# A change to a kernel

A Trainium2 kernel in raw Bass for eight cores. Each change is traced through the code before it is run; then its result is given, and at the end why.

## The inputs

From the reference program:

~~~python
kernel_name = 'mk_seq_preln_d1_jaxref_2048_fac5c6'
def setup_inputs(seed: int = 0):
    np.random.seed(seed)
    _w = jnp.asarray
    def _L0_attn_setup():
        import jax, jax.numpy as jnp
        import numpy as np
        B, S, E, H, G = (2, 2048, 2048, 16, 4)
        D = E // H
        key = jax.random.key(seed)
        ks = jax.random.split(key, 7)
        scale = 1.0 / np.sqrt(E)
        x = jax.random.normal(ks[0], (B, S, E), dtype=jnp.float32)
        Wq = jax.random.normal(ks[1], (H, E, D), dtype=jnp.float32) * scale
        bq = jax.random.normal(ks[2], (H, D), dtype=jnp.float32) * 0.02
        Wk = jax.random.normal(ks[3], (G, E, D), dtype=jnp.float32) * scale
        bk = jax.random.normal(ks[4], (G, D), dtype=jnp.float32) * 0.02
        Wv = jax.random.normal(ks[5], (G, E, D), dtype=jnp.float32) * scale
        bv = jax.random.normal(ks[6], (G, D), dtype=jnp.float32) * 0.02
        return {'x': x, 'Wq': Wq, 'bq': bq, 'Wk': Wk, 'bk': bk, 'Wv': Wv, 'bv': bv}
    _L0_attn_in = _L0_attn_setup()
    def _L0_ffn_setup():
        import jax, jax.numpy as jnp
        import numpy as np
        EPS = 1e-08
        def rms_norm(x, eps=EPS):
            mean = jnp.mean(x, axis=-1, keepdims=True)
            var = jnp.var(x, axis=-1, keepdims=True)
            return (x - mean) / jnp.sqrt(var + eps)
        def activation_quant(x):
            s = 127.0 / jnp.max(jnp.abs(x), axis=-1, keepdims=True)
            return jnp.clip(jnp.round(s * x), -128, 127) / s
        def ternary_matmul(x, w):
            return jnp.matmul(x, jnp.sign(w).T)
        key = jax.random.key(seed)
        k0, k1, k2, k3 = jax.random.split(key, 4)
        B, S, D, H = (4, 2048, 2048, 8192)
        x = jax.random.normal(k0, (B, S, D), dtype=jnp.float32)
        W_g = jax.random.normal(k1, (H, D), dtype=jnp.float32) * 0.01
        W_u = jax.random.normal(k2, (H, D), dtype=jnp.float32) * 0.01
        W_d = jax.random.normal(k3, (D, H), dtype=jnp.float32) * 0.01
        return {'x': x, 'W_g': W_g, 'W_u': W_u, 'W_d': W_d}
    _L0_ffn_in = _L0_ffn_setup()
    _d = {
        "L0_attn_x": _L0_attn_in["x"],
        "L0_attn_Wq": _L0_attn_in["Wq"],
        "L0_attn_bq": _L0_attn_in["bq"],
        "L0_attn_Wk": _L0_attn_in["Wk"],
        "L0_attn_bk": _L0_attn_in["bk"],
        "L0_attn_Wv": _L0_attn_in["Wv"],
        "L0_attn_bv": _L0_attn_in["bv"],
        "L0_ffn_W_g": _L0_ffn_in["W_g"],
        "L0_ffn_W_u": _L0_ffn_in["W_u"],
        "L0_ffn_W_d": _L0_ffn_in["W_d"],
    }
    _x0 = _d["L0_attn_x"]
    _d["L0_attn_x"] = jax.random.normal(jax.random.fold_in(jax.random.key(seed), 1), (4, 4096, 2048), dtype=_x0.dtype)
    del _x0
    return _d
~~~

## The kernel

This version passes the check below.

~~~python
import numpy as np
import ml_dtypes
import concourse.bass as bass
import concourse.mybir as mybir
from concourse.bass_utils import run_bass_kernel_spmd
F32 = mybir.dt.float32
BF16 = mybir.dt.bfloat16
AX = mybir.AxisListType.X
AF = mybir.ActivationFunctionType
ALU = mybir.AluOpType
BF16NP = ml_dtypes.bfloat16
MAGIC = float(1.5 * 2 ** 23)
EXPC = 16.0
RSQ = float(1.0 / np.sqrt(128.0))
EPS1 = 1e-5
EPS2 = 1e-8
NT = 32
NO = 16
EC = 16
H = 16
G = 4
E = 2048
HT = 64
FH = 8192
NGRP = 2
GT = NO // NGRP
TOK = GT * 128
NQ = 4
DTILE = HT // 4
PERGRP = 2 * HT + NQ * DTILE
NW = NGRP * PERGRP
NSTG = 3
NSG = 4
NETB = 6
NSL = 7
def build_program():
    nc = bass.Bass("TRN2", target_bir_lowering=False, dynamic_dma_scratch_size=8192)
    SEM = nc.alloc_semaphore
    d_x = nc.dram_tensor("x_tiles", [NT, 128, E], F32, kind="ExternalInput").ap()
    d_wq = nc.dram_tensor("wq_in", [EC, 128, H * 128], F32, kind="ExternalInput").ap()
    d_wkv = nc.dram_tensor("wkv_in", [EC, 128, 2 * G * 128], F32, kind="ExternalInput").ap()
    d_bq = nc.dram_tensor("bqT", [128, H], F32, kind="ExternalInput").ap()
    d_bk = nc.dram_tensor("bkT", [128, G], F32, kind="ExternalInput").ap()
    d_bv = nc.dram_tensor("bv_bcast", [128, G * 128], F32, kind="ExternalInput").ap()
    d_wg = nc.dram_tensor("w_g", [HT, 128, E], F32, kind="ExternalInput").ap()
    d_wu = nc.dram_tensor("w_u", [HT, 128, E], F32, kind="ExternalInput").ap()
    d_wd = nc.dram_tensor("w_d", [NQ * DTILE, 128, E], F32, kind="ExternalInput").ap()
    d_mask = nc.dram_tensor("mask_tab", [128, 1024], BF16, kind="ExternalInput").ap()
    d_identb = nc.dram_tensor("identb", [128, 128], BF16, kind="ExternalInput").ap()
    d_cst = nc.dram_tensor("cst", [128, 8], F32, kind="ExternalInput").ap()
    d_xln = nc.dram_tensor("xln_scr", [NO, 128, E], BF16).ap()
    d_x1 = nc.dram_tensor("x1_scr", [NO, 128, E], F32).ap()
    d_xq = nc.dram_tensor("xq_scr", [NO, 128, E], BF16).ap()
    d_out = nc.dram_tensor("out", [NO, 128, E], F32, kind="ExternalOutput").ap()
    S0 = (nc.sbuf_base + 31) // 32 * 32
    at = [S0]
    def const(name, shape, dt, size):
        t = nc.alloc_sbuf_tensor_at(name, shape, dt, offset=at[0])
        at[0] += (size + 31) // 32 * 32
        return t
    identb = const("identb_sb", [128, 128], BF16, 256)
    bqT = const("bqT_sb", [128, H], F32, 64)
    bkT = const("bkT_sb", [128, G], F32, 16)
    cst = const("cst_sb", [128, 8], F32, 32)
    stats = const("stats", [128, 24], F32, 96)
    st = const("st", [128, 32], F32, 128)
    qstats = const("qstats", [128, 24], F32, 96)
    qs = const("qs", [128, 16], F32, 64)
    rden = const("rden", [128, 4], F32, 16)
    W = S0 + 1536
    K = W + 65536
    V = K + 32768
    P = V + NT * G * 129 * 2
    assert at[0] <= W and P + 88064 <= nc.sbuf_usable_end
    def SB(name, cols, dt, off):
        return nc.alloc_sbuf_tensor_at(name, [128, cols], dt, offset=off)
    Wq = SB("Wq", EC * H * 128, BF16, W)
    Kt = [SB(f"Kt{g}", NT * 128, BF16, K + 8192 * g) for g in range(G)]
    Vt = SB("Vt", NT * G * 129, BF16, V)
    Wkv = SB("Wkv", EC * 1024, BF16, P)
    xst = [SB(f"xst{i}", E, F32, P + 32768 + 8192 * i) for i in range(3)]
    xtm = [SB(f"xln_tm{i}", E, BF16, P + 57344 + 4096 * i) for i in range(2)]
    xfm = [SB(f"xln_fm{i}", 2 * E, BF16, P + 65536 + 8192 * i) for i in range(2)]
    bvb = SB("bvb", G * 128, F32, P + 81920)
    msk = SB("msk", 1024, BF16, P + 83968)
    Q = [SB(f"Q{i}", H * 128, BF16, P + 4096 * i) for i in range(2)]
    etb = [SB(f"etb{i}", 1024, BF16, P + 8192 + 2048 * i) for i in range(NETB)]
    zt = SB("zt", E, F32, P + 20480)
    xqt = SB("xq_tm", E, BF16, P + 28672)
    xr = [SB(f"xr{i}", E, F32, P + 32768 + 8192 * i) for i in range(2)]
    xqf = [SB(f"xqf{i}", E, BF16, P + 49152 + 4096 * i) for i in range(2)]
    xlo = [SB(f"xlo{i}", E, BF16, P + 57344 + 4096 * i) for i in range(2)]
    xqT = SB("xqT", GT * E, BF16, W)
    stg = [SB(f"stg{i}", E, F32, W + 32768 + 8192 * i) for i in range(NSTG)]
    sg_at = [W + 57344, W + 61440, P + 65536, P + 69632]
    sg = [SB(f"sg{i}", E, BF16, sg_at[i]) for i in range(NSG)]
    pT = SB("pT", HT * TOK, BF16, K)
    gsb = [SB(f"g_sb{i}", TOK, BF16, P + 73728 + 2048 * i) for i in range(2)]
    x1s = [SB(f"x1s{i}", 512, F32, P + 73728 + 2048 * i) for i in range(NSL)]
    Wkv3 = Wkv[:].rearrange("p (c n) -> p c n", c=EC)
    Wq3 = Wq[:].rearrange("p (c n) -> p c n", c=EC)
    Vt4 = Vt[:].rearrange("p (t g d) -> p t g d", t=NT, g=G)
    xqT3 = xqT[:].rearrange("p (t n) -> p t n", t=GT)
    psum0 = (nc.psum_base, nc.psum_top)
    PS = nc.alloc_psum_tensor
    xtr = [PS(f"xtr{i}", [128, E], BF16) for i in range(2)]
    kvp = [PS(f"kvp{i}", [128, 512], F32) for i in range(4)]
    nc.psum_base, nc.psum_top = psum0
    s2 = [PS(f"s2_{i}", [128, 1024], F32) for i in range(2)]
    o_ps = PS("o_ps", [128, 1024], F32)
    qb = [PS(f"qb{i}", [128, 512], F32) for i in range(2)]
    nc.psum_base, nc.psum_top = psum0
    gps, ups = [], []
    for i in range(2):
        gps.append(PS(f"g_ps{i}", [128, TOK], F32))
        ups.append(PS(f"u_ps{i}", [128, TOK], F32))
    nc.psum_base, nc.psum_top = psum0
    dps = [PS(f"d_ps{i}", [128, 512], F32) for i in range(8)]
    def o_head(h):
        c = 512 * (h // 2) + 129 * (h % 2)
        return o_ps[:, c:c + 128], o_ps[:, c:c + 129]
    den = o_ps[:].rearrange("p (b c) -> p b c", b=2)[:, :, 0:258].rearrange(
        "p b (h d) -> p b h d", d=129)[:, :, :, 128:129]
    units = []
    for j in range(NO):
        for g in range(G):
            for i, kp in enumerate([0, j] + list(range(1, j)) if j else [0]):
                units.append((j, g, i, kp))
    NU = len(units)
    def u0(j, g):
        return 2 * j * (j + 1) + g * (j + 1)
    def ud(j, g):
        return u0(j, g) + min(j, 1)
    fill = [("q", 0, g) for g in range(G)]
    for j in range(NO):
        for g in range(G):
            if j + 1 < NO:
                fill.append(("q", j + 1, g))
            if g < 2 and j >= 2:
                fill.append(("x", j - 2, g))
    fill += [("x", j, half) for j in (NO - 2, NO - 1) for half in range(2)]
    nth = {f: m for m, f in enumerate(fill)}
    NF = len(fill)
    pieces = [("v", t, 0) for t in range(4)] + [("k", j, g) for j in range(2) for g in range(G)]
    for j in range(2, NT // 2):
        pieces += [("v", 2 * j, 0), ("v", 2 * j + 1, 0)] + [("k", j, g) for g in range(G)]
    pidx = {p: m for m, p in enumerate(pieces)}
    def atoms(j, i):
        n = j + 1
        return [a for a in range(4) if a * n // 4 == i]
    c_in = SEM("consts_loaded")
    ones_ok = SEM("ones_set")
    wv_in = [SEM(f"wv{i}_loaded") for i in range(4)]
    wk_in = SEM("wk_loaded")
    wq_in = SEM("wq_loaded")
    x_in = [SEM(f"xst{i}_loaded") for i in range(3)]
    bn_ok = SEM("bn_stats_done")
    mv_ok = SEM("mean_var_done")
    sd_ok = SEM("std_done")
    rs_ok = SEM("rstd_done")
    nm_ok = SEM("negmr_done")
    norm_ok = SEM("xln_tm_done")
    xtr_ok = SEM("xtr_done")
    fm_ok = SEM("xln_fm_done")
    kvp_ok = SEM("kv_piece_done")
    vev_ok = SEM("v_evicted")
    kev_ok = SEM("k_evicted")
    xln_out = [SEM(f"xln_fm{i}_stored") for i in range(2)]
    xlo_in = [SEM(f"xlo{i}_loaded") for i in range(2)]
    xr_in = [SEM(f"xr{i}_loaded") for i in range(2)]
    fil_ok = SEM("fill_done")
    fev_ok = SEM("fill_evicted")
    s_ok = SEM("scores_done")
    exp_ok = SEM("exp_done")
    mk_ok = SEM("masked")
    pv_ok = SEM("pv_done")
    rd_ok = SEM("rden_done")
    x1a_ok = SEM("x1_first_bank_done")
    x1_ok = SEM("x1_done")
    x1_out = [SEM(f"xr{i}_stored") for i in range(2)]
    bn2_ok = SEM("bn2_stats_done")
    mv2_ok = SEM("mean_var2_done")
    pool_ok = SEM("pool_step_done")
    z_ok = SEM("z_done")
    am_ok = SEM("absmax_done")
    ram_ok = SEM("absmax_recip_done")
    sc_ok = SEM("quant_scales_done")
    rnd_ok = SEM("z_rounded")
    xqt_ok = SEM("xq_tm_done")
    xq_out = [SEM(f"xqf{i}_stored") for i in range(2)]
    xqT_in = SEM("xqT_loaded")
    w_in = [SEM(f"stg{i}_loaded") for i in range(NSTG)]
    sg_ok = SEM("weights_signed")
    tile_ok = SEM("weight_tile_used")
    si_ok = SEM("silu_done")
    p_ok = SEM("p_done")
    d_ok = SEM("down_bank_done")
    ev_ok = SEM("out_slice_done")
    sl_in = [SEM(f"x1s{i}_loaded") for i in range(NSL)]
    o_out = [SEM(f"x1s{i}_stored") for i in range(NSL)]
    def used(n):
        grp, i = n // PERGRP, n % PERGRP
        return (PERGRP - NQ) * grp + i + 1 - max(0, i - 2 * HT + 1) // DTILE
    def w_src(n):
        i = n % PERGRP
        if i < 2 * HT:
            return (d_wg, d_wu)[i % 2][i // 2]
        return d_wd[i - 2 * HT]
    with nc.Block() as block:
        @block.sync
        def _(y):
            y.dma_start(out=xst[0][:], in_=d_x[0]).then_inc(x_in[0], 16)
            for sb_t, src in ((identb, d_identb), (bqT, d_bq), (bkT, d_bk), (cst, d_cst),
                              (bvb, d_bv), (msk, d_mask)):
                y.dma_start(out=sb_t[:], in_=src).then_inc(c_in, 16)
            for t in range(1, 3):
                y.dma_start(out=xst[t][:], in_=d_x[t]).then_inc(x_in[t], 16)
            for t in range(NT):
                if t + 3 < NT:
                    y.wait_ge(norm_ok, t + 1)
                    y.dma_start(out=xst[t % 3][:], in_=d_x[t + 3]).then_inc(x_in[t % 3], 16)
                if t % 2 == 0:
                    j = t // 2
                    y.wait_ge(fm_ok, t + 1)
                    y.dma_start(out=d_xln[j], in_=xfm[j % 2][:, 0:E]).then_inc(xln_out[j % 2], 16)
            def load_xlo(j):
                y.wait_ge(xln_out[j % 2], 16 * (j // 2 + 1))
                y.dma_start(out=xlo[j % 2][:], in_=d_xln[j]).then_inc(xlo_in[j % 2], 16)
            def load_w(n):
                if n >= NSTG:
                    y.wait_ge(sg_ok, n - NSTG + 1)
                y.dma_start(out=stg[n % NSTG][:], in_=w_src(n)).then_inc(w_in[n % NSTG], 16)
            def store_xqf(j):
                y.wait_ge(fev_ok, nth["x", j, 1] + 1)
                y.dma_start(out=d_xq[j], in_=xqf[j % 2][:]).then_inc(xq_out[j % 2], 16)
            def load_xqT(grp):
                y.wait_ge(xq_out[0], 16 * GT // 2 * (grp + 1))
                y.wait_ge(xq_out[1], 16 * GT // 2 * (grp + 1))
                y.dma_start(out=xqT3, in_=d_xq[GT * grp:GT * grp + GT].transpose([1, 0, 2])
                            ).then_inc(xqT_in, 16)
            y.wait_ge(xtr_ok, NT)
            load_xlo(0)
            load_xlo(1)
            y.wait_ge(norm_ok, NT)
            for j in range(2):
                y.dma_start(out=xr[j][:], in_=d_x[2 * j]).then_inc(xr_in[j], 16)
            for j in range(NO):
                if j + 2 < NO:
                    y.wait_ge(fil_ok, nth["q", j, 3] + 1)
                    load_xlo(j + 2)
                if j >= 2:
                    store_xqf(j - 2)
                if j == NO - 1:
                    load_w(3)
                y.wait_ge(x1_ok, G * (j + 1))
                y.dma_start(out=d_x1[j], in_=xr[j % 2][:]).then_inc(x1_out[j % 2], 16)
                if j + 2 < NO:
                    y.wait_ge(x1_out[j % 2], 16 * (j // 2 + 1))
                    y.wait_ge(z_ok, j + 1)
                    y.dma_start(out=xr[j % 2][:], in_=d_x[2 * (j + 2)]).then_inc(xr_in[j % 2], 16)
                if j == NO - 2:
                    y.wait_ge(fil_ok, nth["q", NO - 1, 3] + 1)
                    for n in range(NSTG):
                        load_w(n)
                    load_xqT(0)
            store_xqf(NO - 2)
            for n in range(4, 7):
                load_w(n)
            store_xqf(NO - 1)
            for n in range(7, NW):
                if n == 2 * HT + 8:
                    y.wait_ge(tile_ok, 2 * HT)
                    load_xqT(1)
                load_w(n)
        @block.gpsimd
        def _(gp):
            wkv = d_wkv.rearrange("c p n -> p c n")
            for i in range(4):
                gp.dma_start(out=Wkv3[:, 4 * i:4 * i + 4, 512:1024],
                             in_=wkv[:, 4 * i:4 * i + 4, 512:1024]).then_inc(wv_in[i], 16)
            for i in range(4):
                gp.dma_start(out=Wkv3[:, 4 * i:4 * i + 4, 0:512],
                             in_=wkv[:, 4 * i:4 * i + 4, 0:512]).then_inc(wk_in, 16)
            gp.memset(Vt4[:, :, :, 128:129], 1.0).then_inc(ones_ok, 1)
            for c in range(EC):
                gp.wait_ge(fm_ok, 4 + 3 * c // 2)
                gp.dma_start(out=Wq3[:, c, :], in_=d_wq[c]).then_inc(wq_in, 16)
            gp.wait_ge(c_in, 16 * 6)
            for j in range(NO):
                k = 7 * j
                gp.wait_ge(mv2_ok, j + 1)
                gp.tensor_tensor(qs[:, 2:3], qs[:, 1:2], cst[:, 1:2], ALU.add).then_inc(pool_ok, 1)
                gp.wait_ge(pool_ok, k + 1)
                gp.tensor_tensor(qs[:, 3:4], qs[:, 2:3], cst[:, 0:1], ALU.pow).then_inc(pool_ok, 1)
                gp.wait_ge(pool_ok, k + 2)
                gp.tensor_tensor(qs[:, 4:5], qs[:, 3:4], qs[:, 3:4], ALU.mult).then_inc(pool_ok, 1)
                gp.wait_ge(pool_ok, k + 3)
                gp.tensor_tensor(qs[:, 5:6], qs[:, 4:5], qs[:, 1:2], ALU.mult).then_inc(pool_ok, 1)
                gp.wait_ge(pool_ok, k + 4)
                gp.tensor_tensor(qs[:, 6:7], qs[:, 5:6], cst[:, 2:3], ALU.add).then_inc(pool_ok, 1)
                gp.wait_ge(pool_ok, k + 5)
                gp.tensor_tensor(qs[:, 7:8], qs[:, 6:7], cst[:, 0:1], ALU.pow).then_inc(pool_ok, 1)
                gp.wait_ge(pool_ok, k + 6)
                gp.tensor_tensor(qs[:, 8:9], qs[:, 3:4], qs[:, 7:8], ALU.mult).then_inc(pool_ok, 1)
            def load_slice(s):
                if s >= NSL:
                    gp.wait_ge(o_out[s % NSL], 16 * (s // NSL))
                grp, q, t = s // 32, s // 8 % 4, s % 8
                if s % 32 < NSL and s % NSL < 2:
                    gp.wait_ge(p_ok, HT * (grp + 1))
                gp.dma_start(out=x1s[s % NSL][:], in_=d_x1[GT * grp + t][:, 512 * q:512 * q + 512]
                             ).then_inc(sl_in[s % NSL], 16)
            def store_slice(s):
                grp, q, t = s // 32, s // 8 % 4, s % 8
                gp.wait_ge(ev_ok, s + 1)
                gp.dma_start(out=d_out[GT * grp + t][:, 512 * q:512 * q + 512], in_=x1s[s % NSL][:]
                             ).then_inc(o_out[s % NSL], 16)
            gp.wait_ge(x1_out[0], 16 * NO // 2)
            gp.wait_ge(x1_out[1], 16 * NO // 2)
            gp.wait_ge(mk_ok, G * NO)
            NS = NGRP * NQ * 8
            for grp in range(NGRP):
                for s in range(32 * grp, 32 * grp + NSL):
                    load_slice(s)
                for s in range(32 * grp, 32 * grp + 32):
                    store_slice(s)
                    if s >= 32 * grp + 1 and s - 1 + NSL < 32 * grp + 32:
                        load_slice(s - 1 + NSL)
            for i in range(NSL):
                gp.wait_ge(o_out[i], 16 * len(range(i, NS, NSL)))
        @block.vector
        def _(v):
            def bn(t):
                v.wait_ge(x_in[t % 3], 16 * (t // 3 + 1))
                for c in range(4):
                    i = v.bn_stats(stats[:, 6 * c:6 * c + 6], xst[t % 3][:, 512 * c:512 * c + 512])
                i.then_inc(bn_ok, 1)
                v.wait_ge(bn_ok, t + 1)
                v.bn_aggr(st[:, 8 * (t % 4):8 * (t % 4) + 2], stats[:]).then_inc(mv_ok, 1)
            def rstd(t):
                b = 8 * (t % 4)
                v.wait_ge(sd_ok, t + 1)
                v.reciprocal(st[:, b + 3:b + 4], st[:, b + 2:b + 3]).then_inc(rs_ok, 1)
                v.wait_ge(rs_ok, t + 1)
                v.tensor_scalar(st[:, b + 4:b + 5], st[:, b:b + 1], st[:, b + 3:b + 4], -1.0,
                                ALU.mult, ALU.mult).then_inc(nm_ok, 1)
            def fm(t):
                v.wait_ge(xtr_ok, t + 1)
                if t >= 4:
                    v.wait_ge(kvp_ok, pidx["k", t // 2 - 2, G - 1] + 1)
                    if t % 2 == 0:
                        v.wait_ge(xln_out[t // 2 % 2], 16 * (t // 4))
                v.tensor_copy(xfm[t // 2 % 2][:, E * (t % 2):E * (t % 2) + E], xtr[t % 2][:]
                              ).then_inc(fm_ok, 1)
            def vev(t):
                idx = pidx["v", t, 0]
                v.wait_ge(kvp_ok, idx + 1)
                v.tensor_tensor(Vt4[:, t, :, 0:128],
                                kvp[idx % 4][:].rearrange("p (g d) -> p g d", g=G),
                                bvb[:].rearrange("p (g d) -> p g d", g=G), ALU.add
                                ).then_inc(vev_ok, 1)
            for j in range(-2, NT // 2):
                for h in range(2):
                    if j >= 0:
                        if j == 0 and h == 0:
                            v.wait_ge(c_in, 16 * 6)
                            v.wait_ge(ones_ok, 1)
                        if j != 1:
                            vev(2 * j + h)
                        elif h == 0:
                            vev(2)
                            vev(3)
                    if 2 * j + 4 + h < NT:
                        bn(2 * j + 4 + h)
                    if 0 <= 2 * j + 2 + h < NT:
                        fm(2 * j + 2 + h)
                    if 2 * j + 4 + h < NT:
                        rstd(2 * j + 4 + h)
            def q_evict(j, g):
                m = nth["q", j, g]
                v.wait_ge(fil_ok, m + 1)
                v.tensor_tensor(Q[j % 2][:, 512 * g:512 * g + 512].rearrange("p (h q) -> p h q", h=4),
                                qb[m % 2][:].rearrange("p (h q) -> p h q", h=4),
                                bqT[:, 4 * g:4 * g + 4].unsqueeze(2).broadcast_to([128, 4, 128]),
                                ALU.add).then_inc(fev_ok, 1)
            def xq_evict(j, half):
                m = nth["x", j, half]
                v.wait_ge(fil_ok, m + 1)
                if j >= 2 and half == 0:
                    v.wait_ge(xq_out[j % 2], 16 * (j // 2))
                v.tensor_copy(xqf[j % 2][:, 1024 * half:1024 * half + 1024],
                              qb[m % 2][:].bitcast(BF16)).then_inc(fev_ok, 1)
            def mask(j, g):
                v.wait_ge(exp_ok, ud(j, g) + 1)
                e = etb[ud(j, g) % NETB]
                v.tensor_tensor(e[:], e[:], msk[:], ALU.mult).then_inc(mk_ok, 1)
            def x1(j, g):
                v.wait_ge(pv_ok, u0(j, g) + j + 1)
                v.reciprocal(rden[:].rearrange("p (b h d) -> p b h d", b=2, d=1), den).then_inc(rd_ok, 1)
                v.wait_ge(rd_ok, G * j + g + 1)
                if g == 0:
                    v.wait_ge(xr_in[j % 2], 16 * (j // 2 + 1))
                for h in range(4):
                    cs = slice(512 * g + 128 * h, 512 * g + 128 * h + 128)
                    i = v.scalar_tensor_tensor(xr[j % 2][:, cs], o_head(h)[0], rden[:, h:h + 1],
                                               xr[j % 2][:, cs], ALU.mult, ALU.add)
                    if h == 1:
                        i.then_inc(x1a_ok, 1)
                i.then_inc(x1_ok, 1)
            def quant(j, piece):
                x = xr[j % 2]
                if piece == 0:
                    v.wait_ge(x1_ok, G * (j + 1))
                    for c in range(4):
                        i = v.bn_stats(qstats[:, 6 * c:6 * c + 6], x[:, 512 * c:512 * c + 512])
                    i.then_inc(bn2_ok, 1)
                    v.wait_ge(bn2_ok, j + 1)
                    v.bn_aggr(qs[:, 0:2], qstats[:]).then_inc(mv2_ok, 1)
                elif piece == 1:
                    v.wait_ge(pool_ok, 7 * (j + 1))
                    v.tensor_scalar(zt[:], x[:], qs[:, 0:1], qs[:, 8:9],
                                    ALU.subtract, ALU.mult).then_inc(z_ok, 1)
                elif piece == 2:
                    v.wait_ge(z_ok, j + 1)
                    v.reduce_max(qs[:, 9:10], zt[:], axis=AX,
                                 apply_absolute_value=True).then_inc(am_ok, 1)
                    v.wait_ge(am_ok, j + 1)
                    v.reciprocal(qs[:, 10:11], qs[:, 9:10]).then_inc(ram_ok, 1)
                    v.tensor_scalar(qs[:, 12:13], qs[:, 9:10], float(1.0 / 127.0), None, ALU.mult)
                    v.wait_ge(ram_ok, j + 1)
                    v.tensor_scalar(qs[:, 11:12], qs[:, 10:11], 127.0, None,
                                    ALU.mult).then_inc(sc_ok, 1)
                else:
                    v.wait_ge(sc_ok, j + 1)
                    v.tensor_scalar(zt[:], zt[:], qs[:, 11:12], MAGIC,
                                    ALU.mult, ALU.add).then_inc(rnd_ok, 1)
                    v.wait_ge(rnd_ok, j + 1)
                    if j >= 1:
                        v.wait_ge(fil_ok, nth["x", j - 1, 1] + 1)
                    v.tensor_scalar(xqt[:], zt[:], MAGIC, qs[:, 12:13],
                                    ALU.subtract, ALU.mult).then_inc(xqt_ok, 1)
            for g in range(G):
                q_evict(0, g)
            for j in range(NO):
                for g in range(G):
                    mask(j, g)
                    if j >= 1:
                        quant(j - 1, g)
                    if j + 1 < NO:
                        q_evict(j + 1, g)
                    if g < 2 and j >= 2:
                        xq_evict(j - 2, g)
                    x1(j, g)
            for half in range(2):
                xq_evict(NO - 2, half)
            for piece in range(4):
                quant(NO - 1, piece)
            for half in range(2):
                xq_evict(NO - 1, half)
            for grp in range(NGRP):
                for ht in range(HT):
                    k, n = HT * grp + ht, PERGRP * grp + 2 * ht
                    v.wait_ge(tile_ok, used(n + 1))
                    v.wait_ge(si_ok, k + 1)
                    if k == 32:
                        for i in range(2):
                            v.wait_ge(x1_out[i], 16 * NO // 2)
                            v.wait_ge(xq_out[i], 16 * NO // 2)
                    v.tensor_tensor(pT[:, TOK * ht:TOK * ht + TOK], ups[ht % 2][:], gsb[ht % 2][:],
                                    ALU.mult).then_inc(p_ok, 1)
                for s in range(32 * grp, 32 * grp + 32):
                    v.wait_ge(d_ok, s + 1)
                    v.wait_ge(sl_in[s % NSL], 16 * (s // NSL + 1))
                    v.tensor_tensor(x1s[s % NSL][:], dps[s % 8][:], x1s[s % NSL][:],
                                    ALU.add).then_inc(ev_ok, 1)
        @block.scalar
        def _(s):
            def norm(t):
                b = 8 * (t % 4)
                s.wait_ge(mv_ok, t + 1)
                s.activation(st[:, b + 2:b + 3], st[:, b + 1:b + 2], AF.Sqrt,
                             bias=cst[:, 1:2]).then_inc(sd_ok, 1)
                s.wait_ge(nm_ok, t + 1)
                if t >= 2:
                    s.wait_ge(xtr_ok, t - 1)
                s.activation(xtm[t % 2][:], xst[t % 3][:], AF.Identity, bias=st[:, b + 4:b + 5],
                             scale=st[:, b + 3:b + 4]).then_inc(norm_ok, 1)
            def kev(j, g):
                idx = pidx["k", j, g]
                s.wait_ge(kvp_ok, idx + 1)
                s.activation(Kt[g][:, 256 * j:256 * j + 256], kvp[idx % 4][:, 0:256], AF.Identity,
                             bias=bkT[:, g:g + 1]).then_inc(kev_ok, 1)
            def sign(n):
                s.wait_ge(w_in[n % NSTG], 16 * (n // NSTG + 1))
                if n >= NSG:
                    grp, i = (n - NSG) // PERGRP, (n - NSG) % PERGRP - 2 * HT
                    if i >= 0 and i % DTILE == DTILE - 1:
                        s.wait_ge(d_ok, 32 * grp + 8 * (i // DTILE + 1))
                    else:
                        s.wait_ge(tile_ok, used(n - NSG))
                s.activation(sg[n % NSG][:], stg[n % NSTG][:], AF.Sign).then_inc(sg_ok, 1)
            s.wait_ge(c_in, 16 * 6)
            for j in range(-2, NT // 2):
                if 2 * j + 4 < NT:
                    norm(2 * j + 4)
                if j >= 0:
                    kev(j, 0)
                if 2 * j + 5 < NT:
                    norm(2 * j + 5)
                if j >= 0:
                    for g in range(1, G):
                        kev(j, g)
            for u, (j, g, i, kp) in enumerate(units):
                s.wait_ge(s_ok, u + 1)
                if u >= NETB:
                    s.wait_ge(pv_ok, u - NETB + 1)
                s.activation(etb[u % NETB][:], s2[u % 2][:], AF.Exp, bias=-EXPC,
                             scale=RSQ).then_inc(exp_ok, 1)
                if j == NO - 1 and i == j and g >= 1:
                    sign(g - 1)
            sign(3)
            for grp in range(NGRP):
                for ht in range(HT):
                    k, n = HT * grp + ht, PERGRP * grp + 2 * ht
                    s.wait_ge(tile_ok, used(n))
                    if k >= 2:
                        s.wait_ge(p_ok, k - 1)
                    if grp >= 1 and ht < 2:
                        s.wait_ge(o_out[ht], 16 * len(range(ht, 32 * grp, NSL)))
                    s.activation(gsb[ht % 2][:], gps[ht % 2][:], AF.Silu).then_inc(si_ok, 1)
                    sign(n + NSG)
                    sign(n + NSG + 1)
                for n in range(PERGRP * grp + 2 * HT + NSG, min(NW, PERGRP * (grp + 1) + NSG)):
                    sign(n)
        @block.tensor
        def _(te):
            def tr(t):
                te.wait_ge(norm_ok, t + 1)
                if t >= 2:
                    te.wait_ge(fm_ok, t - 1)
                for c in range(EC):
                    i = te.transpose(xtr[t % 2][:, 128 * c:128 * c + 128],
                                     xtm[t % 2][:, 128 * c:128 * c + 128], identb[:])
                i.then_inc(xtr_ok, 1)
            def piece_free(idx):
                if idx >= 4:
                    kind, t, g = pieces[idx - 4]
                    if kind == "v":
                        te.wait_ge(vev_ok, t + 1)
                    else:
                        te.wait_ge(kev_ok, G * t + g + 1)
            def v_piece(t):
                idx = pidx["v", t, 0]
                te.wait_ge(fm_ok, t + 1)
                piece_free(idx)
                for c in range(EC):
                    if t == 0 and c % 4 == 0:
                        te.wait_ge(wv_in[c // 4], 16)
                    o = E * (t % 2) + 128 * c
                    i = te.matmul(kvp[idx % 4][:], xfm[t // 2 % 2][:, o:o + 128],
                                  Wkv3[:, c, 512:1024], start=(c == 0), stop=(c == EC - 1))
                i.then_inc(kvp_ok, 1)
            def k_piece(j, g):
                idx = pidx["k", j, g]
                piece_free(idx)
                x2 = xfm[j % 2][:].rearrange("p (t n) -> p t n", t=2)
                for c in range(EC):
                    i = te.matmul(kvp[idx % 4][:, 0:256].rearrange("p (t n) -> p t n", t=2),
                                  Wkv3[:, c, 128 * g:128 * g + 128], x2[:, :, 128 * c:128 * c + 128],
                                  start=(c == 0), stop=(c == EC - 1))
                i.then_inc(kvp_ok, 1)
            te.wait_ge(c_in, 16 * 6)
            tr(0)
            tr(1)
            v_piece(0)
            v_piece(1)
            tr(2)
            v_piece(2)
            tr(3)
            v_piece(3)
            te.wait_ge(wk_in, 16 * 4)
            for j in range(2):
                for g in range(G):
                    k_piece(j, g)
                    if j == 0 and g % 2:
                        tr(4 + g // 2)
            for j in range(2, NT // 2):
                v_piece(2 * j)
                if 2 * j + 2 < NT:
                    tr(2 * j + 2)
                v_piece(2 * j + 1)
                k_piece(j, 0)
                if 2 * j + 3 < NT:
                    tr(2 * j + 3)
                for g in range(1, G):
                    k_piece(j, g)
            def bank_free(m):
                if m >= 2:
                    te.wait_ge(fev_ok, m - 1)
            def q_atom(j, g, a):
                m = nth["q", j, g]
                if a == 0:
                    bank_free(m)
                    te.wait_ge(xlo_in[j % 2], 16 * (j // 2 + 1))
                h = 4 * g + a
                for c in range(EC):
                    i = te.matmul(qb[m % 2][:, 128 * a:128 * a + 128], Wq3[:, c, 128 * h:128 * h + 128],
                                  xlo[j % 2][:, 128 * c:128 * c + 128],
                                  start=(c == 0), stop=(c == EC - 1))
                if a == 3:
                    i.then_inc(fil_ok, 1)
            def xq_tr(j, half):
                m = nth["x", j, half]
                te.wait_ge(xqt_ok, j + 1)
                bank_free(m)
                ps = qb[m % 2][:].bitcast(BF16)
                for c in range(8):
                    cc = 8 * half + c
                    i = te.transpose(ps[:, 128 * c:128 * c + 128],
                                     xqt[:, 128 * cc:128 * cc + 128], identb[:])
                i.then_inc(fil_ok, 1)
            def qk(u):
                j, g, i, kp = units[u]
                if i == 0:
                    te.wait_ge(fev_ok, nth["q", j, g] + 1)
                if u >= 2:
                    te.wait_ge(exp_ok, u - 1)
                for half in range(2):
                    kt = 2 * kp + half
                    ins = te.matmul(s2[u % 2][:, 512 * half:512 * half + 512],
                                    Kt[g][:, 128 * kt:128 * kt + 128],
                                    Q[j % 2][:, 512 * g:512 * g + 512], start=True, stop=True)
                ins.then_inc(s_ok, 1)
            def pv(u):
                j, g, i, kp = units[u]
                n = G * j + g
                te.wait_ge(exp_ok, u + 1)
                if u == ud(j, g):
                    te.wait_ge(mk_ok, n + 1)
                if i == 0 and n >= 1:
                    te.wait_ge(x1a_ok, n)
                for half in range(2):
                    kt = 2 * kp + half
                    for h in range(4):
                        if i == 0 and n >= 1 and half == 0 and h == 2:
                            te.wait_ge(x1_ok, n)
                        ins = te.matmul(o_head(h)[1],
                                        etb[u % NETB][:, 512 * half + 128 * h:512 * half + 128 * h + 128],
                                        Vt4[:, kt, g, :],
                                        start=(i == 0 and half == 0 and h % 2 == 0),
                                        stop=(i == j and half == 1 and h % 2 == 1))
                ins.then_inc(pv_ok, 1)
            te.wait_ge(vev_ok, NT)
            te.wait_ge(kev_ok, G * NT // 2)
            te.wait_ge(wq_in, 16 * EC)
            te.wait_ge(ones_ok, 1)
            for g in range(G):
                for a in range(4):
                    q_atom(0, g, a)
            qk(0)
            qk(1)
            for u, (j, g, i, kp) in enumerate(units):
                if j + 1 < NO:
                    for a in atoms(j, i):
                        q_atom(j + 1, g, a)
                if i == j and g < 2 and j >= 2:
                    xq_tr(j - 2, g)
                pv(u)
                if u + 2 < NU:
                    qk(u + 2)
            for half in range(2):
                xq_tr(NO - 2, half)
            def w_tile(n):
                te.wait_ge(sg_ok, n + 1)
                return sg[n % NSG]
            for grp in range(NGRP):
                te.wait_ge(xqT_in, 16 * (grp + 1))
                for ht in range(HT):
                    k = HT * grp + ht
                    if k == 1:
                        for half in range(2):
                            xq_tr(NO - 1, half)
                    for which, ps in enumerate((gps[ht % 2], ups[ht % 2])):
                        n = PERGRP * grp + 2 * ht + which
                        w = w_tile(n)
                        if ht >= 2:
                            te.wait_ge((si_ok, p_ok)[which], k - 1)
                        elif grp == 1:
                            te.wait_ge(ev_ok, 32 * grp - 6 + 4 * ht + 2 * which)
                        elif ht == 1 and which == 0:
                            te.wait_ge(x1_ok, G * NO)
                        elif ht == 1:
                            te.wait_ge(fev_ok, NF)
                        for hf in range(2):
                            for c in range(EC):
                                i = te.matmul(
                                    ps[:, 512 * hf:512 * hf + 512].rearrange("p (t n) -> p t n", t=4),
                                    w[:, 128 * c:128 * c + 128],
                                    xqT3[:, 4 * hf:4 * hf + 4, 128 * c:128 * c + 128],
                                    start=(c == 0), stop=(c == EC - 1))
                        i.then_inc(tile_ok, 1)
                for q in range(NQ):
                    for it in range(DTILE):
                        n = PERGRP * grp + 2 * HT + DTILE * q + it
                        w = w_tile(n)
                        if q == 0:
                            te.wait_ge(p_ok, HT * grp + min(HT, 4 * it + 4))
                        for t in range(8):
                            if it == 0 and q == 0:
                                te.wait_ge((si_ok, p_ok)[t // 2 % 2], HT * grp + HT - 1 + t // 4)
                            elif it == 0:
                                te.wait_ge(ev_ok, 32 * grp + 8 * (q - 1) + t + 1)
                            for cc in range(4):
                                hc = 4 * it + cc
                                i = te.matmul(dps[t][:], pT[:, TOK * hc + 128 * t:TOK * hc + 128 * t + 128],
                                              w[:, 512 * cc:512 * cc + 512],
                                              start=(it == 0 and cc == 0),
                                              stop=(it == DTILE - 1 and cc == 3))
                            if it == DTILE - 1:
                                i.then_inc(d_ok, 1)
                        if it < DTILE - 1:
                            i.then_inc(tile_ok, 1)
    return nc
def _prep_inputs(x_b, par, shared):
    m = dict(shared)
    x = x_b.reshape(NO, 2, 128, E)
    m["x_tiles"] = np.ascontiguousarray(x[:, ::-1] if par else x).reshape(NT, 128, E)
    tab = np.zeros((128, 2, 4, 128), dtype=BF16NP)
    tri = (np.arange(128)[:, None] <= np.arange(128)[None, :]).astype(BF16NP)
    tab[:, 0] = tri[:, None, :]
    tab[:, 1] = float(par)
    m["mask_tab"] = np.ascontiguousarray(tab.reshape(128, 1024))
    return m
def _shared(Wq, bq, Wk, bk, Wv, bv, Wg, Wu, Wd):
    m = {}
    m["wq_in"] = np.ascontiguousarray(
        Wq.reshape(H, EC, 128, 128).transpose(1, 2, 0, 3).reshape(EC, 128, H * 128))
    wkv = np.concatenate([Wk, Wv], axis=0)
    m["wkv_in"] = np.ascontiguousarray(
        wkv.reshape(2 * G, EC, 128, 128).transpose(1, 2, 0, 3).reshape(EC, 128, 2 * G * 128))
    m["bqT"] = np.ascontiguousarray(bq.T)
    m["bkT"] = np.ascontiguousarray(bk.T)
    m["bv_bcast"] = np.ascontiguousarray(np.broadcast_to(bv.reshape(1, G * 128), (128, G * 128)))
    for name, w in (("w_g", Wg), ("w_u", Wu)):
        m[name] = np.ascontiguousarray(
            w.reshape(HT, 128, EC, 128).transpose(0, 3, 2, 1).reshape(HT, 128, E))
    m["w_d"] = np.ascontiguousarray(
        Wd.reshape(NQ, 512, DTILE, 4, 128).transpose(0, 2, 4, 3, 1).reshape(NQ * DTILE, 128, E))
    m["identb"] = np.eye(128, dtype=BF16NP)
    cc = np.zeros((128, 8), dtype=np.float32)
    cc[:, 0] = -0.5
    cc[:, 1] = EPS1
    cc[:, 2] = EPS2
    m["cst"] = cc
    return m
def kernel(L0_attn_x, L0_attn_Wq, L0_attn_bq, L0_attn_Wk, L0_attn_bk,
           L0_attn_Wv, L0_attn_bv, L0_ffn_W_g, L0_ffn_W_u, L0_ffn_W_d):
    x = np.asarray(L0_attn_x, dtype=np.float32)
    B, S, _ = x.shape
    nc = build_program()
    shared = _shared(*[np.asarray(a, np.float32) for a in
                       (L0_attn_Wq, L0_attn_bq, L0_attn_Wk, L0_attn_bk, L0_attn_Wv, L0_attn_bv,
                        L0_ffn_W_g, L0_ffn_W_u, L0_ffn_W_d)])
    in_maps = [_prep_inputs(x[c // 2], c % 2, shared) for c in range(8)]
    res = run_bass_kernel_spmd(nc, in_maps, core_ids=list(range(8)))
    out = np.empty((B, S, E), dtype=np.float32)
    for c in range(8):
        b, par = c // 2, c % 2
        out[b].reshape(NT, 128, E)[par::2] = np.asarray(res.results[c]["out"]).reshape(NO, 128, E)
    return out
~~~

## The check

Each version is built for the chip and then run in the instruction-level simulator with its race detector on. The run must end, and the outputs must be finite and agree with the reference within bounds. A version can fail by a data race, a semaphore race, a deadlock, NaN or inf, wrong values, a read of memory that it has not written, or a refusal by the build. The simulator fills memory that was never written with NaN and refuses most reads of bytes that still belong to an earlier tile.

## Change 1, to the kernel above

~~~diff
--- before.py
+++ after.py
@@ -218,6 +218,8 @@
             for t in range(NT):
                 if t + 3 < NT:
                     y.wait_ge(norm_ok, t + 1)
+                    if t == 1:
+                        y.wait_ge(wk_in, 16 * 2)
                     y.dma_start(out=xst[t % 3][:], in_=d_x[t + 3]).then_inc(x_in[t % 3], 16)
                 if t % 2 == 0:
                     j = t // 2
@@ -310,22 +312,12 @@
                     gp.wait_ge(p_ok, HT * (grp + 1))
                 gp.dma_start(out=x1s[s % NSL][:], in_=d_x1[GT * grp + t][:, 512 * q:512 * q + 512]
                              ).then_inc(sl_in[s % NSL], 16)
-            def store_slice(s):
-                grp, q, t = s // 32, s // 8 % 4, s % 8
-                gp.wait_ge(ev_ok, s + 1)
-                gp.dma_start(out=d_out[GT * grp + t][:, 512 * q:512 * q + 512], in_=x1s[s % NSL][:]
-                             ).then_inc(o_out[s % NSL], 16)
             gp.wait_ge(x1_out[0], 16 * NO // 2)
             gp.wait_ge(x1_out[1], 16 * NO // 2)
             gp.wait_ge(mk_ok, G * NO)
             NS = NGRP * NQ * 8
-            for grp in range(NGRP):
-                for s in range(32 * grp, 32 * grp + NSL):
-                    load_slice(s)
-                for s in range(32 * grp, 32 * grp + 32):
-                    store_slice(s)
-                    if s >= 32 * grp + 1 and s - 1 + NSL < 32 * grp + 32:
-                        load_slice(s - 1 + NSL)
+            for s in range(NS):
+                load_slice(s)
             for i in range(NSL):
                 gp.wait_ge(o_out[i], 16 * len(range(i, NS, NSL)))
         @block.vector
@@ -370,9 +362,11 @@
                         elif h == 0:
                             vev(2)
                             vev(3)
+                    if j == 0:
+                        fm(2 + h)
                     if 2 * j + 4 + h < NT:
                         bn(2 * j + 4 + h)
-                    if 0 <= 2 * j + 2 + h < NT:
+                    if j != 0 and 0 <= 2 * j + 2 + h < NT:
                         fm(2 * j + 2 + h)
                     if 2 * j + 4 + h < NT:
                         rstd(2 * j + 4 + h)
@@ -499,6 +493,12 @@
                     else:
                         s.wait_ge(tile_ok, used(n - NSG))
                 s.activation(sg[n % NSG][:], stg[n % NSTG][:], AF.Sign).then_inc(sg_ok, 1)
+            def store_quarter(grp, q):
+                for t in range(8):
+                    n = 32 * grp + 8 * q + t
+                    s.wait_ge(ev_ok, n + 1)
+                    s.dma_start(out=d_out[GT * grp + t][:, 512 * q:512 * q + 512],
+                                in_=x1s[n % NSL][:]).then_inc(o_out[n % NSL], 16)
             s.wait_ge(c_in, 16 * 6)
             for j in range(-2, NT // 2):
                 if 2 * j + 4 < NT:
@@ -530,8 +530,13 @@
                     s.activation(gsb[ht % 2][:], gps[ht % 2][:], AF.Silu).then_inc(si_ok, 1)
                     sign(n + NSG)
                     sign(n + NSG + 1)
-                for n in range(PERGRP * grp + 2 * HT + NSG, min(NW, PERGRP * (grp + 1) + NSG)):
-                    sign(n)
+                for q in range(NQ):
+                    for it in range(DTILE):
+                        n = PERGRP * grp + 2 * HT + NSG + DTILE * q + it
+                        if n < NW:
+                            sign(n)
+                        if it == DTILE - 2:
+                            store_quarter(grp, q)
         @block.tensor
         def _(te):
             def tr(t):
@@ -660,14 +665,14 @@
             qk(0)
             qk(1)
             for u, (j, g, i, kp) in enumerate(units):
+                if u + 2 < NU:
+                    qk(u + 2)
                 if j + 1 < NO:
                     for a in atoms(j, i):
                         q_atom(j + 1, g, a)
                 if i == j and g < 2 and j >= 2:
                     xq_tr(j - 2, g)
                 pv(u)
-                if u + 2 < NU:
-                    qk(u + 2)
             for half in range(2):
                 xq_tr(NO - 2, half)
             def w_tile(n):
~~~

### Trace

1. Hunks in order.
 - Sync, x loop: at `t == 1` a new `y.wait_ge(wk_in, 16 * 2)` before the load of `d_x[4]` into `xst[1]`. Touches `wk_in`.
 - Gpsimd: `store_slice` and the interleaved loop go; `for s in range(NS): load_slice(s)` remains. Touches `x1s`, `sl_in`, `o_out`.
 - Vector: at `j == 0`, `fm(2 + h)` moves ahead of `bn(4 + h)`. Touches `xfm[1]`, `xtr`, `fm_ok`, `stats`.
 - Scalar: new `store_quarter`, DMAs from `x1s` to `d_out`, incrementing `o_out`.
 - Scalar: the down-phase sign loop becomes q by it, with a store at `it == DTILE - 2`.
 - Tensor: `qk(u + 2)` moves ahead of the fills and `pv(u)`. Touches `s2`, `Q`, `exp_ok`, `fev_ok`.

2. The new sync wait. The increments are `gp.dma_start(out=Wkv3[:, 4 * i:4 * i + 4, 0:512], ...).then_inc(wk_in, 16)` for i = 0..3, issued consecutively with no wait between them. The total is 64, and the existing reader is `te.wait_ge(wk_in, 16 * 4)`, which only the full set meets. The new wait asks for 32. Which DMAs give the 32?
 The Trainium skill's DMA page says the 16 engines post their +1s independently, and that two DMAs in flight on one semaphore can fill each other's count; it also says that DMAs on one engine are not ordered in completion. So 32 may come from pieces 0 and 1, from 2 and 3, or from parts of all four. An intermediate level here is met by differing increments.

3. Does anything else order those four? Between i = 0 and i = 3 nothing on gpsimd waits, and all four can be in flight when sync reaches t = 1. For contrast, `c_in` is waited only at 96 of 6 DMAs and `wq_in` only at 256 of 16, both totals. `wv_in` has one semaphore per piece. `x_in`, `w_in`, `xq_out` and `sl_in` do have intermediate waits; for example `w_in[0]` gets its second 16 only after `load_w(3)` waits `sg_ok` 1, itself after sign(0) waited `w_in[0]` at 16. Those levels are single-valued. The new one is not. No data depends on it: sync then loads `d_x[4]`, whose buffer is freed by `norm_ok` 2. Hence no wrong bytes and no hang follow, since the wk DMAs are issued unconditionally. What remains is an ambiguous wait, which is a semaphore race by definition.

4. Gpsimd loads. s = 0 waits `p_ok` 64 because slots 0 and 1 share bytes with `gsb` (P+73728, 2048 bytes each). s = 7 waits `o_out[0]` at 16, the store of slice 0. Can a load of group 1 now reach `gsb` too early? s = 32, 33, 34 use slots 4, 5, 6; s = 35 and 36 use slots 0 and 1, and `s % 32` is 3 and 4, below 7, so both wait `p_ok` 128. Closed by that line. Last trip: s = 63, slot 0, waits `o_out[0]` at 144, the ninth store of that slot (s = 56). The final waits still cover all stores.

5. Scalar stores. `s.wait_ge(ev_ok, n + 1)` precedes each DMA, and the ScalarE queue may issue HWDGE. Slot reuse: the load of n+7 waits the full `o_out` count of n, so each `o_out[i]` is a chain with ordered levels. For group 1, silu at ht 0 and 1 waits `o_out[ht]` at 16 * 5 = 80, which are slices 0, 7, 14, 21, 28 and 1, 8, 15, 22, 29, all stored by ScalarE at group 0's quarters.

6. Can ScalarE block tensor through `store_quarter`? At q = 0, it = 14, the last sign was of local tile 128 + 4 + 14 = 146, so tiles of q 0 (128..143) and three of q 1 are signed. Tensor can finish it = 15 and raise `d_ok` 8. Vector then needs `sl_in`: slices 0..6 are loaded, and slice 7 waits the store of slice 0, which ScalarE issues after `ev_ok` 1. No cycle. Next, sign at it = 15 waits `d_ok` 8, already met. In the last quarter n = 372 + it, guarded by `n < NW` (384), while the store still runs at it = 14. Group 0 covers local 132..195, the same 64 tiles as before.

7. Vector reorder. New order at j = 0: vev(0), fm(2), bn(4), rstd(4), vev(1), fm(3), bn(5), rstd(5). fm(2) needs `xtr_ok` 3, so tr(2), which needs `norm_ok` 3 from j = -1, and v_pieces 0 and 1, which need fm 0 and 1. fm(3) needs tr(3), issued after v_piece(2), which needs `fm_ok` 3, given by fm(2). fm order is still 0, 1, 2, 3, so counts hold. bn(4) rewrites `st` columns 0..1 only after `x_in[1]` 32, which follows `norm_ok` 2. No fault here.

8. Tensor reorder. qk(u+2) writes `s2[u % 2]` and waits `exp_ok` u+1, the exp that reads it. First trips: u = 0 gives qk(2), `fev_ok` 3, and the four q(0, g) evictions precede everything. u = 2 gives qk(4), unit (1,0), `fev_ok` 5: q_atom(1,0) was issued at u = 0 and its eviction precedes x1(0,0) on vector. u = 3 gives qk(5), i = 1, with no fev wait.
 Middle: at i = j-1 of (j, 3), qk of (j+1, 0, 0) needs q(j+1, 0), filled in (j, 0) and evicted there. At j = 15, ScalarE's sign(0) needs loads gated by x1(14,3), all earlier pvs. At the last u, `u + 2 < NU` stops the call. Q slices are rewritten by q(j+1, g) only after fills issued later than the qk of j-1, and the tensor page says matmuls complete in program order. Neither a cycle nor a race is found.

9. Weighing. Every moved access is covered by its wait; the only unclosed point is the wait on `wk_in` at 32 out of 64 from four unordered DMAs. It is met early, on every schedule, and changes no value. The forecast is a semaphore race report at that wait; the residual doubt is whether the checker credits the four same-queue DMAs with an order.

Verdict before the run: it fails with a semaphore race (chance of passing: 24 in 100).

### Result

The version failed with a semaphore race.

~~~text
SemaphoreRace: SP (I-119) waits for semaphore $106 wk_loaded >= 32, which can be met by Pool (I-1140) (incremented it to 16), Pool (I-1141) (incremented it to 32) and also by Pool (I-1142) (incremented it to 48), Pool (I-1143) (incremented it to 64): on hardware the wait may pass after either.
~~~

## Trying a fix

Steps 2 and 3 found it: SP's I-119 is the wait for 32 on wk_loaded, and Pool's I-1140 to I-1143 are the four K-weight DMAs. A repair must make the level unique; one semaphore per half keeps the wait on the first half.

~~~diff
--- before.py
+++ after.py
@@ -152,5 +152,5 @@
     ones_ok = SEM("ones_set")
     wv_in = [SEM(f"wv{i}_loaded") for i in range(4)]
-    wk_in = SEM("wk_loaded")
+    wk_in = [SEM(f"wk{i}_loaded") for i in range(2)]
     wq_in = SEM("wq_loaded")
     x_in = [SEM(f"xst{i}_loaded") for i in range(3)]
@@ -220,5 +220,5 @@
                     y.wait_ge(norm_ok, t + 1)
                     if t == 1:
-                        y.wait_ge(wk_in, 16 * 2)
+                        y.wait_ge(wk_in[0], 16 * 2)
                     y.dma_start(out=xst[t % 3][:], in_=d_x[t + 3]).then_inc(x_in[t % 3], 16)
                 if t % 2 == 0:
@@ -283,5 +283,5 @@
             for i in range(4):
                 gp.dma_start(out=Wkv3[:, 4 * i:4 * i + 4, 0:512],
-                             in_=wkv[:, 4 * i:4 * i + 4, 0:512]).then_inc(wk_in, 16)
+                             in_=wkv[:, 4 * i:4 * i + 4, 0:512]).then_inc(wk_in[i // 2], 16)
             gp.memset(Vt4[:, :, :, 128:129], 1.0).then_inc(ones_ok, 1)
             for c in range(EC):
@@ -584,5 +584,6 @@
             tr(3)
             v_piece(3)
-            te.wait_ge(wk_in, 16 * 4)
+            te.wait_ge(wk_in[0], 16 * 2)
+            te.wait_ge(wk_in[1], 16 * 2)
             for j in range(2):
                 for g in range(G):
~~~

Each half's semaphore gets 32 from two DMAs and is waited on only at that total, so no other increment can meet a wait. TensorE still waits for all four pieces, and the DMAs depend on nothing, so no cycle arises. One more semaphore is taken. The residual risk is a fault hidden behind the first report, in the moved stores, fm or qk; recounting their waits shows none. Chance of passing: 88 in 100.

The patched version passed the check.

The pass confirms that waiting on each half's full 32 satisfies the checker, and that no second fault shows behind the first report; the patched version was not run on a chip. The patch cures the fault: sync still waits for the first two K-weight DMAs only, and tensor for all four. It gives up nothing of the change. The other hunks passed only together, so none is proven alone.

## Why change 1 failed

A wait names particular DMAs only if no other increment can meet its level. The checker's message applies this rule, and the Trainium skill's DMA page supports it: the 16 engines post their increments independently. Before the change, the one reader of `wk_in` asked for the total.

On a chip the early pass would harm nothing in this kernel (not run): sync next loads `d_x[4]` into `xst[1]`, which `norm_ok` frees.

The trace in hindsight. Steps 2 and 3 hold and decide the case.

Step 8's counts hold: `fev_ok` 3 for qk(2) and `fev_ok` 5 for qk(4). In `fill`, ("q", 0, 2) has index 2, so 3 is right; unit 4 is (1, 0), and ("q", 1, 0) has index 4, so 5 is right too.

Step 8 is also right that at j = 15 ScalarE's sign(0) needs loads gated by x1(14,3): in sync they follow `x1_ok` 60. The further wait there, on `fil_ok` for q(15, 3), is for fills that tensor issues before the last pv of (14, 3), so it adds nothing to the argument.

The first result settles step 9's doubt: the checker grants the increments of the four same-queue DMAs no order at this wait. The patched version's pass agrees with steps 4 to 8, which found no other fault.

To carry over. When a change adds a wait on a semaphore that several unordered DMAs share, check that it asks for their full total. A partial count is safe only where every increment left out is ordered after the wait or after the increments counted. Otherwise it names no particular DMA, even if nothing after the wait reads the data.
